# A change to a kernel

A Trainium2 kernel in raw Bass for eight cores. Each change is traced through the code before it is run; then its result is given, and at the end why.

## The inputs

The reference program's inputs, by name, type and shape, before any split over the cores:

~~~text
x: float32 [32, 64, 256]
ctx_2048: float32 [32, 64, 256]
L0_xattn_gamma: float32 [64]
L0_xattn_beta: float32 [64]
L0_xattn_Wq: float32 [512, 64]
L0_xattn_bq: float32 [512]
L0_xattn_Wkv: float32 [1024, 64]
L0_xattn_bkv: float32 [1024]
L0_xattn_Wo: float32 [64, 512]
L0_xattn_bo: float32 [64]
L1_xattn_ln1_w: float32 [256]
L1_xattn_ln1_b: float32 [256]
L1_xattn_ln2_w: float32 [256]
L1_xattn_ln2_b: float32 [256]
L1_xattn_maa_x: float32 [256]
L1_xattn_maa_w: float32 [256]
L1_xattn_maa_k: float32 [256]
L1_xattn_maa_v: float32 [256]
L1_xattn_maa_r: float32 [256]
L1_xattn_maa_g: float32 [256]
L1_xattn_maa_w1: float32 [256, 160]
L1_xattn_maa_w2: float32 [5, 32, 256]
L1_xattn_time_decay: float32 [256]
L1_xattn_decay_w1: float32 [256, 64]
L1_xattn_decay_w2: float32 [64, 256]
L1_xattn_faaaa: float32 [32, 8, 1]
L1_xattn_Wr: float32 [256, 256]
L1_xattn_Wk: float32 [256, 256]
L1_xattn_Wv: float32 [256, 256]
L1_xattn_Wg: float32 [256, 256]
L1_xattn_Wo: float32 [256, 256]
L1_xattn_gn_w: float32 [256]
L1_xattn_gn_b: float32 [256]
L1_xattn_fmaa_k: float32 [256]
L1_xattn_fmaa_r: float32 [256]
L1_xattn_fWk: float32 [256, 256]
L1_xattn_fWr: float32 [256, 256]
L1_xattn_fWv: float32 [256, 256]
~~~

## The kernel

This version passes the check below. Parts that the changes do not touch are left out, as marked.

~~~python
import numpy as np
import concourse.bass as bass
from concourse import mybir
from concourse.alu_op_type import AluOpType as ALU
from contextlib import ExitStack
from typing import Callable, NamedTuple
FP32 = mybir.dt.float32
FR = mybir.dt.float32r
BF16 = mybir.dt.bfloat16
ACT = mybir.ActivationFunctionType
CORES = 8
B_ALL, L, C = 32, 64, 256
B = B_ALL // CORES
P = 128
PAIRS = B // 2
# ... lines 16 to 20 left out
T = B * L
TT = T // P
CT = C // P
HS = 8
MAA = 5
# ... lines 26 to 33 left out
FIELDS = [*[(n, CT) for n in VECTORS],
          ("maa_w1", CT * MAA * MD), ("maa_w2", 4 * C), ("maa_w2g", C), ("decay_w1", CT * DD), ("decay_w2", C),
          *[(n, CT * C) for n in SQUARES],
          ("ones8", P), ("mean8", P), ("centre8", P), ("spread", HS * P), ("gather", HS * P)]
def offsets(fields):
    at, out = 0, {}
    for name, width in fields:
        out[name] = (at, width)
        at += width
    return out, at
OFF, WIDTH = offsets(FIELDS)
OFF0, WIDTH0 = offsets(FIELDS0)
PARTS0 = [0, OFF0["wq"][0], OFF0["wv"][0], WIDTH0]
def build(nc, dram):
    with ExitStack() as es:
        def sb(name, shape, dtype=FP32):
            return es.enter_context(nc.sbuf_tensor(name, shape, dtype))
        def sem(name):
            return es.enter_context(nc.semaphore(name))
        shared = Shared(nc, es, sb, sem)
# ... lines 54 to 82 left out
class Shared:
    def __init__(self, nc, es, sb, sem):
        self.banks = [es.enter_context(nc.psum_tensor(f"bank{b}", [P, 512], FP32)) for b in range(8)]
# ... lines 86 to 94 left out
        self.spread = sb("spread_fr", [P, HS, P], FR)
        self.gn_half = sb("gn_half", [P, 2, CT])
        self.wd = sb("wd", [P, CT, B, L])
        self.a = sb("a", [P, CT * HS, B, L])
        self.xx = sb("xx", [P, CT, T])
# ... lines 100 to 102 left out
    def par(self, name, *dims):
        at, width = OFF[name]
        v = self.params[:, at:at + width]
        return v.rearrange("p (a b) -> p a b", a=dims[0]) if dims else v
    def keep_clock(self, nc, bank, n):
        for _ in range(n):
            nc.tensor.matmul(bank[:, :], self.idle[:, 0:P], self.idle[:, :], start=True, stop=True)
class Norm:
    def __init__(self, sb, sem, name):
# ... lines 112 to 115 left out
        self.xa = sb("xa_" + name, [P, CT, B, L + 1])
        self.sx = sb("sx_" + name, [P, CT, T])
# ... lines 118 to 130 left out
    def inverse_std(self, nc, act, eps, j):
# ... lines 132 to 135 left out
        nc.scalar.activation(self.rstd[:, j:j + 1], self.rstd[:, j:j + 1], ACT.Exp, scale=-0.5)\
            .then_inc(self.rstd_done, 1)
    def normalise(self, nc, dve, X, j):
        dve.wait_ge(self.rstd_done, j + 1)
        nc.vector.tensor_scalar(self.xh[:, j, :], X[:, j, :], self.mom[:, j, 0:1], self.rstd[:, j:j + 1],
                                ALU.subtract, ALU.mult).then_inc(self.normalised, 1)
    def turn(self, nc, pe, banks, ident, tokens):
        for j in tokens:
            pe.wait_ge(self.normalised, j + 1)
            for c in range(CT):
                ins = nc.tensor.transpose(banks[c][:, j * P:(j + 1) * P], self.xh[:, j, c * P:(c + 1) * P],
# ... lines 147 to 149 left out
    def tokens_before(self, c, tokens):
        return by_sample(self.sx[:, c, :])[:, tokens, :], self.xa[:, c, tokens, 0:L], self.xa[:, c, tokens, 1:L + 1]
    def affine(self, nc, act, banks, weight, bias, samples, done=0):
        for c in range(CT):
            act.wait_ge(self.turned, done + c + 1)
            nc.scalar.activation(self.xa[:, c, samples, 1:L + 1], by_sample(banks[c][:, 0:T])[:, samples, :],
                                 ACT.Identity, scale=weight[:, c:c + 1], bias=bias[:, c:c + 1])\
# ... lines 157 to 160 left out
        difference, before, token = self.tokens_before(c, samples)
        nc.vector.tensor_tensor(difference, before, token, ALU.subtract).then_inc(self.diff_done, 1)
def by_sample(t):
    return t.rearrange("p (b l) -> p b l", l=L)
PAIR_SAMPLES = [slice(0, 2), slice(2, 4)]
def low_inputs(nc, dve, shared, pair):
# ... lines 167 to 170 left out
    for c in range(CT):
        dve.wait_ge(N1.diff_done, done + c + 1)
        difference, _, token = N1.tokens_before(c, samples)
        nc.vector.scalar_tensor_tensor(by_sample(shared.xx[:, c, :])[:, samples, :], difference,
                                       shared.par("maa_x")[:, c:c + 1], token, ALU.mult, ALU.add)\
            .then_inc(shared.low_input, 1)
def low_products(nc, pe, shared, pair, low_banks):
    maa_w1 = shared.par("maa_w1", CT)
    for ci in range(CT):
        pe.wait_ge(shared.low_input, CT * pair + ci + 1)
        for bank, cols in zip(low_banks, (slice(0, P), slice(P, P + MD))):
            ins = nc.tensor.matmul(bank, maa_w1[:, ci, cols], shared.xx[:, ci, pair * P:(pair + 1) * P],
# ... lines 183 to 185 left out
def attention(nc, sb, sem, shared, dram):
    banks, X, ident, norm1 = shared.banks, shared.X, shared.ident, shared.norm1
    p0 = sb("params0_sb", [P, WIDTH0])
    def par0(name, *dims):
        at, width = OFF0[name]
        t = p0[:, at:at + width]
# ... lines 192 to 196 left out
    HALF_PAIRS = [(h, copy) for h in range(2) for copy in range(2)]
# ... lines 198 to 200 left out
    spread = sb("spread_sq", [P, PAIRS])
# ... lines 202 to 218 left out
    score_banks = banks[0:3]
    turned = banks[3:5]
    acc = [banks[5][:, s * C:(s + 1) * C] for s in range(2)]
    misc = [banks[6], banks[7]]
    block_mean, block_var = misc[0][:, 0:PAIRS], misc[0][:, PAIRS:2 * PAIRS]
    qk_fold = [b[:, 0:HP * CC].rearrange("p (v c) -> p v c", v=HP) for b in banks[0:2]]
    bias_fold = banks[2][:, 0:2 * HP].rearrange("p (v h) -> p v h", h=2)
    z_fold = [b[:, 0:HP * CC].rearrange("p (v c) -> p v c", v=HP) for b in banks[3:5]]
    def scores(g, h):
        return score_banks[(2 * g + h) % 3]
    def by_head(bank):
        return bank[:, :].rearrange("p (h c) -> p h c", h=H)
    def shape3(bank):
        return bank[:, :].rearrange("p (a n) -> p a n", a=2)
# ... lines 233 to 276 left out
    MISC = [("qq", 0), ("qq", 1), ("qq", 2), ("z", 0), ("qq", 3), ("z", 1),
# ... lines 278 to 291 left out
    def gpsimd(pool):
        pool.wait_ge(loaded0[2], 16)
        nc.gpsimd.tensor_copy(ident[:, :], par0("ident")).then_inc(ident_copied, 1)
        def normalise(g, h):
            s = g % 2
            pool.wait_ge(recip_ready, 2 * g + h + 1)
            for q in range(QT):
                n = 2 * h + q
                row = probs[:, s, h, q, :]
                nc.gpsimd.tensor_scalar(row, row, recip[:, s, n:n + 1], 1.0, ALU.mult, ALU.mult)\
                    .then_inc(norm_ready, 1)
        for g in range(UNITS):
            for h in range(2):
                normalise(g, h)
            if g == UNITS // 2 + 1:
# ... lines 307 to 313 left out
                nc.gpsimd.memset(shared.wd[:, :, :, 0:1], 0.0).then_inc(shared.constants_ready, 1)
                pool.wait_ge(loaded_params, 16)
                at = OFF["gn_w"][0]
                nc.gpsimd.tensor_scalar(shared.gn_half.rearrange("p a c -> p (a c)"),
                                        shared.params[:, at:at + 2 * CT], 0.5, 0.0, ALU.mult, ALU.add)\
                    .then_inc(shared.constants_ready, 1)
            if g > UNITS // 2 and g % 2:
                per_unit = HS // (UNITS // 4)
                first = (g - UNITS // 2) // 2 * per_unit
                for t in range(first, first + per_unit):
                    nc.gpsimd.tensor_copy(shared.spread[:, t, :], shared.par("spread", HS)[:, t, :])\
                        .then_inc(shared.constants_ready, 1)
    def vector(dve):
# ... lines 327 to 339 left out
        nc.vector.tensor_tensor(spread[:, :], offset[:, :], offset[:, :], ALU.mult).then_inc(gn_offsets, 1)
        dve.wait_ge(gn_offsets, 2)
        nc.vector.tensor_tensor(spread[:, :], spread[:, :], var, ALU.add).then_inc(gn_offsets, 1)
        dve.wait_ge(qk_folded, 1)
        nc.vector.tensor_scalar(wqk[:, :, 1, :], qk_fold[1], SCALE, None, ALU.mult).then_inc(wqk_by_dve, 1)
        dve.wait_ge(gn_rstd, 1)
        nc.vector.tensor_scalar(gn_scale[:, :], rstd[:, :], par0("gamma"), None, ALU.mult).then_inc(gn_affine, 1)
        dve.wait_ge(gn_affine, 1)
        nc.vector.tensor_tensor(shift_neg[:, :], gn_scale[:, :], block_mean, ALU.mult).then_inc(gn_affine, 1)
        dve.wait_ge(gn_affine, 2)
        nc.vector.tensor_scalar(gn_shift[:, :], shift_neg[:, :], -1.0, par0("beta"), ALU.mult, ALU.add)\
            .then_inc(gn_affine, 1)
        dve.wait_ge(gn_affine, 3)
        for p in range(PAIRS):
            nc.vector.tensor_scalar(xn[:, p, :], X[:, p, :], gn_scale[:, p:p + 1], gn_shift[:, p:p + 1],
                                    ALU.mult, ALU.add).then_inc(xn_ready, 1)
        dve.wait_ge(bias_folded, 1)
        for h in range(2):
            nc.vector.tensor_scalar(qq_bias[HALF[h], :], bias_fold[HALF[h], :, h], SCALE, None, ALU.mult)\
# ... lines 359 to 404 left out
        for g in range(UNITS):
# ... lines 406 to 422 left out
            if g == 0:
                dve.wait_ge(out_bias_folded, 1)
                nc.vector.tensor_tensor(out_bias[:, :], par0("bo"), banks[5][:, 0:1], ALU.add)\
# ... lines 426 to 437 left out
    def scalar(act):
# ... lines 439 to 446 left out
        nc.scalar.activation(rstd[:, :], rstd[:, :], ACT.Exp, scale=-0.5).then_inc(gn_rstd, 1)
        act.wait_ge(qk_folded, 1)
        nc.scalar.activation(wqk[:, :, 0, :], qk_fold[0], ACT.Copy, scale=SCALE).then_inc(wqk_by_act, 1)
# ... lines 450 to 460 left out
        def take(kind, n):
# ... lines 462 to 466 left out
            else:
                act.wait_ge(z_full, n + 1)
                nc.scalar.copy(z[:, n, 0, :, :], by_head(misc[0])).then_inc(z_by_act, 1)
        def take_pT(g):
# ... lines 471 to 473 left out
            nc.scalar.copy(pT[:, g % 2, 0, :, :], shape3(turned[0])).then_inc(pT_by_act, 1)
# ... lines 475 to 480 left out
        nc.scalar.copy(wz[:, :, 0, :], z_fold[0]).then_inc(wz_by_act, 1)
# ... lines 482 to 501 left out
    def tensor(pe):
# ... lines 503 to 509 left out
        for v in range(HP):
            for h, copy in HALF_PAIRS:
                ins = nc.tensor.matmul(qk_fold[h][HALF[copy], v, :], wq[HALF[h], v, :], wk[HALF[h], v, :],
# ... lines 513 to 515 left out
        nc.tensor.matmul(block_var, block, spread[:, :], start=True, stop=True).then_inc(gn_vars, 1)
# ... lines 517 to 521 left out
        def product(kind, n):
            at = MISC.index((kind, n))
            if at > 0:
                kind_was, n_was = MISC[at - 1]
# ... lines 526 to 572 left out
                    ins = nc.tensor.transpose(turned[h][:, k * C + q * P:k * C + q * P + P],
                                              probs[:, g % 2, h, q, k * P:(k + 1) * P], ident[:, :])
            ins.then_inc(turned_ready, 1)
        def attend(g):
            m, v = divmod(g, HP)
            if g == 0:
                pe.wait_ge(out_bias_ready, 1)
            if v == 0:
                pe.wait_ge(z_by_act, m + 1)
                pe.wait_ge(z_by_dve, m + 1)
                if m > 0:
                    pe.wait_ge(residual_added, m)
            pe.wait_ge(pT_by_act, g + 1)
            pe.wait_ge(pT_by_dve, g + 1)
            for k in range(QT):
                for h in range(2):
                    ins = nc.tensor.matmul(acc[m % 2][HALF[h]], z[:, m, k, 2 * v + h, :], pT[:, g % 2, h, k, :],
                                           start=v == 0 and k == 0, stop=v == HP - 1 and k == QT - 1,
                                           skip_group_check=True)
            ins.then_inc(attended, 1)
        product("qq", 0)
        product("qq", 1)
        score(0)
        product("qq", 2)
        pe.wait_ge(loaded0[2], 16)
        for v in range(HP):
            for h, copy in HALF_PAIRS:
                ins = nc.tensor.matmul(z_fold[h][HALF[copy], v, :], wv[HALF[h], v, :], wo[HALF[h], v, :],
                                       start=True, stop=True)
        ins.then_inc(z_folded, 1)
        for v in range(HP):
            for rows in HALF:
                ins = nc.tensor.matmul(banks[5][rows, 0:1], wo[:, v, :], bv[:, v:v + 1],
                                       start=v == 0, stop=v == HP - 1, skip_group_check=True)
        ins.then_inc(out_bias_folded, 1)
        score(1)
        product("z", 0)
        pe.wait_ge(ident_copied, 1)
        for g in range(UNITS):
            m, v = divmod(g, HP)
            if g + 2 < UNITS:
                score(g + 2)
            if g in IN_SLOT:
                product(*IN_SLOT[g])
            turn(g, 0)
            turn(g, 1)
            if g == 0:
                product("qq", 3)
            if g > 0:
                attend(g - 1)
            if m == B - 1 and v == 0:
                pe.wait_ge(z_by_act, B)
                pe.wait_ge(z_by_dve, B)
                norm1.turn(nc, pe, misc, ident, [0])
        attend(UNITS - 1)
        low_products(nc, pe, shared, 0, low_banks_of(shared, 0))
        shared.keep_clock(nc, banks[0], 7)
    return Layer(sync, gpsimd, vector, scalar, tensor)
def low_banks_of(shared, pair):
    one, two = ((6, 7), (4, 5))[pair]
    return shared.banks[one][:, 0:P], shared.banks[two][0:MD, 0:P]
def rwkv(nc, sb, sem, shared, dram):
    par, banks, X, ident = shared.par, shared.banks, shared.X, shared.ident
    N1, N2, wd, a = shared.norm1, shared.norm2, shared.wd, shared.a
    ones8, mean8, centre8 = par("ones8"), par("mean8"), par("centre8")
    gather = par("gather", HS)
    maa_w1, maa_w2, maa_w2g = par("maa_w1", CT), par("maa_w2", 4), par("maa_w2g")
    decay_w1, decay_w2 = par("decay_w1", CT), par("decay_w2")
    W = {n: par(n, CT) for n in SQUARES}
    vec = {n: par(n) for n in VECTORS}
    low1 = sb("low1", [P, T])
    low2 = sb("low2", [MD, T])
    xj = [sb(f"xj{j}", [P, CT, T]) for j in range(MAA)]
    dh = sb("dh", [DD, T])
    we = sb("we", [P, CT, T])
    r, k, v1, g, uk, own, yd, sq, rstd = (
        sb(n, [P, CT, T]) for n in ("r", "k", "v1", "g", "uk", "own", "yd", "sq", "group_rstd"))
    vhi, vlo = (sb(n, [P, CT, T], FR) for n in ("vhi", "vlo"))
    RING = 6
    LAG = 3
# ... lines 653 to 665 stand in the diff
             "key_relu", "key_squared", "receptance_product", "receptance_tanh", "value_product", "value_gated",
             "output_ready", "stored"]
    S = {n: sem("l1_" + n) for n in names}
    decay_low = banks[6][0:DD, 0:T]
    bank = [bank[:, 0:T] for bank in banks]
    turn1 = y = [bank[0], bank[1]]
    turn2 = [[bank[0], bank[1]], [bank[7], bank[6]]]
    mix_banks = [[bank[2], bank[3]], [bank[0], bank[1]], [bank[2], bank[3]], [bank[0], bank[1]], [bank[0], bank[1]]]
    MIX_BEFORE = {2: 0, 3: 1, 4: 3}
    HALVES = [slice(0, P), slice(P, T)]
# ... lines 676 to 684 stand in the diff
    MIX = ("w", "k", "v", "r", "g")
    SRC = {"w": 0, "k": 1, "v": 2, "r": 3, "g": 4}
    MIXED_BY_POOL = ("k", "r")
# ... lines 688 to 693 stand in the diff
        by_dve = n in RS_BY_DVE
        engine.wait_ge(S["rs_by_dve" if by_dve else "rs_by_pool"], count(n, by_dve))
    def wait_mixed(engine, name):
        by_pool = name in MIXED_BY_POOL
        own = [m for m in MIX if (m in MIXED_BY_POOL) == by_pool]
        engine.wait_ge(S["mixed_by_pool" if by_pool else "mixed_by_dve"], own.index(name) + 1)
    def tiles_by_sample(t):
        return t.rearrange("p c (b l) -> p c b l", b=B)
    def sync(sp):
        for b in range(TT):
            sp.wait_ge(S["output_ready"], sum(1 for piece in VALUES if piece[0] <= b))
            sp.dma_start(dram["out_dram"][b], X[:, b, :]).then_inc(S["stored"], 16)
        sp.wait_ge(S["stored"], 16 * TT)
    def gpsimd(pool):
        for name in MIXED_BY_POOL:
# ... lines 709 to 715 stand in the diff
            if n == 0 or t == 0:
                pool.wait_ge(S["r_taken"], c + 1)
            if n >= RING:
                pool.wait_ge(S["rs_summed"], n - RING + 1)
            nc.gpsimd.tensor_tensor(rs[:, n % RING, :], r[:, c, :], s[:, n % RING, :], ALU.mult)\
                .then_inc(S["rs_by_pool"], 1)
    def vector(dve):
        def mixed(dst, N, weight, c, done, samples):
            nc.vector.scalar_tensor_tensor(by_sample(dst[:, c, :])[:, samples, :],
                                           by_sample(N.sx[:, c, :])[:, samples, :],
                                           vec[weight][:, c:c + 1], N.xa[:, c, samples, 1:L + 1],
                                           ALU.mult, ALU.add).then_inc(done, 1)
        dve.wait_ge(shared.constants_ready, 3 + HS)
        for c in range(CT):
            dve.wait_ge(N1.turned, CT + c + 1)
            nc.vector.tensor_scalar(N1.xa[:, c, PAIR_SAMPLES[1], 1:L + 1], by_sample(turn1[c][:, P:T]),
                                    vec["ln1_w"][:, c:c + 1], vec["ln1_b"][:, c:c + 1], ALU.mult, ALU.add)\
                .then_inc(N1.affine_done, 1)
        low_inputs(nc, dve, shared, 1)
        def add_token(name):
            dve.wait_ge(S["mix_difference"], mix_count(MIX.index(name)))
            x = tiles_by_sample(xj[SRC[name]][:, :, :])
            nc.vector.tensor_tensor(x, x, N1.xa[:, :, :, 1:L + 1], ALU.add).then_inc(S["mixed_by_dve"], 1)
        def mix_difference(i, c, half=None):
            name = MIX[i]
            tokens = slice(0, T) if half is None else HALVES[half]
            dve.wait_ge(S["mix_product"], mix_count(i, c, 0 if half == 0 else 1))
            nc.vector.scalar_tensor_tensor(xj[SRC[name]][:, c, tokens], mix_banks[i][c][:, tokens],
                                           vec["maa_" + name][:, c:c + 1], N1.sx[:, c, tokens],
                                           ALU.add, ALU.mult).then_inc(S["mix_difference"], 1)
        def mix_in(i, half=None):
            for c in range(CT):
                mix_difference(i, c, half)
            if MIX[i] not in MIXED_BY_POOL and half != 0:
                add_token(MIX[i])
        for i in range(2):
            mix_in(i, 0)
        for i in range(2):
            mix_in(i, 1)
        for i in range(2, MAA - 1):
            mix_in(i)
        def v_low(c):
            dve.wait_ge(S["v_high"], c + 1)
            nc.vector.tensor_tensor(vlo[:, c, :], v_bank[c], vhi[:, c, :].bitcast(FP32), ALU.subtract)\
                .then_inc(S["v_low"], 1)
        def ruk(c):
            dve.wait_ge(S["r_taken"], c + 1)
            nc.vector.scalar_tensor_tensor(uk[:, c, :], k[:, c, :], vec["faaaa"][:, c:c + 1], r[:, c, :],
                                           ALU.mult, ALU.mult).then_inc(S["ruk_ready"], 1)
        def own_part(c):
            dve.wait_ge(S["ruk_summed"], c + 1)
            dve.wait_ge(S["v_taken"], c + 1)
            nc.vector.tensor_tensor(own[:, c, :], ruk_bank[c], v1[:, c, :], ALU.mult).then_inc(S["own_ready"], 1)
        def gate(c):
# ... lines 770 to 775 stand in the diff
            if n >= RING:
                dve.wait_ge(S["rs_summed"], n - RING + 1)
            nc.vector.tensor_tensor(rs[:, n % RING, :], r[:, c, :], s[:, n % RING, :], ALU.mult)\
                .then_inc(S["rs_by_dve"], 1)
        def step(n):
# ... lines 781 to 795 stand in the diff
            if part == 0:
                dve.wait_ge(S["group_rstd"], c + 1)
                nc.vector.scalar_tensor_tensor(yd[:, c, :], y[c], shared.gn_half[:, 0, c:c + 1],
                                               rstd[:, c, :], ALU.mult, ALU.mult).then_inc(S["scaled"], 1)
            if part == 1:
                dve.wait_ge(S["scaled"], c + 1)
                dve.wait_ge(S["gate_ready"], c + 1)
# ... lines 803 to 811 stand in the diff
                products_with_r(n)
            for between in BETWEEN.get(n, ()):
                between()
        for c in range(CT):
            gate(c)
        for c in range(CT):
            for part in range(2):
                group_norm(c, part)
        def residual(b):
            dve.wait_ge(S["output_product"], b + 1)
            nc.vector.tensor_tensor(X[:, b, :], output_bank[b], X[:, b, :], ALU.add)\
                .then_inc(S["residual_added"], 1)
        residual(0)
        dve.wait_ge(S["residual_added"], 1)
        N2.moments(nc, dve, X, 0)
        residual(1)
        N2.normalise(nc, dve, X, 0)
        dve.wait_ge(S["residual_added"], 2)
        N2.moments(nc, dve, X, 1)
        dve.wait_ge(N2.turned, 2)
        nc.vector.tensor_scalar(N2.xa[:, 1, PAIR_SAMPLES[0], 1:L + 1], by_sample(turn2[0][1][:, 0:P]),
                                vec["ln2_w"][:, 1:2], vec["ln2_b"][:, 1:2], ALU.mult, ALU.add)\
            .then_inc(S["affine_by_dve"], 1)
        def difference(b):
            dve.wait_ge(N2.affine_done, 1 if b == 0 else 1 + CT)
            if b == 0:
                dve.wait_ge(S["affine_by_dve"], 1)
                dve.wait_ge(N2.state_in, 1)
            samples = PAIR_SAMPLES[b]
            nc.vector.tensor_tensor(tiles_by_sample(N2.sx[:, :, :])[:, :, samples, :],
                                    N2.xa[:, :, samples, 0:L], N2.xa[:, :, samples, 1:L + 1],
                                    ALU.subtract).then_inc(N2.diff_done, 1)
        def mixes_of(b):
            dve.wait_ge(N2.diff_done, b + 1)
            for dst, weight, done in ((fk, "fmaa_k", S["key_input"]), (fr, "fmaa_r", S["receptance_input"])):
                for c in range(CT):
                    mixed(dst, N2, weight, c, done, PAIR_SAMPLES[b])
        difference(0)
        N2.normalise(nc, dve, X, 1)
        mixes_of(0)
        difference(1)
        mixes_of(1)
        for b in range(TT):
            dve.wait_ge(S["key_relu"], b + 1)
            nc.vector.tensor_tensor(kk[:, b, :], kk[:, b, :], kk[:, b, :], ALU.mult).then_inc(S["key_squared"], 1)
        def gate_value(n):
            b, cols, bank_cols = VALUES[n]
            dve.wait_ge(S["value_product"], n + 1)
            dve.wait_ge(S["receptance_tanh"], b + 1)
            nc.vector.scalar_tensor_tensor(rr[:, b, cols], rr[:, b, cols], 1.0, bank_cols, ALU.add, ALU.mult)\
                .then_inc(S["value_gated"], 1)
        def add_value(n):
            b, cols, _ = VALUES[n]
            dve.wait_ge(S["value_gated"], n + 1)
            nc.vector.scalar_tensor_tensor(X[:, b, cols], rr[:, b, cols], 0.5, X[:, b, cols], ALU.mult, ALU.add)\
                .then_inc(S["output_ready"], 1)
        gate_value(0)
        add_value(0)
        for part in (gate_value, add_value):
            for n in range(1, len(VALUES)):
                part(n)
    def scalar(act):
        act.preload_act_table(ACT.Tanh)
        for pair in range(PAIRS):
            for n, (low, bank) in enumerate(zip((low1, low2), low_banks_of(shared, pair))):
                act.wait_ge(shared.low_product, 2 * pair + n + 1)
                nc.scalar.activation(low[:, pair * P:(pair + 1) * P], bank, ACT.Tanh).then_inc(S["low_tanh"], 1)
        act.wait_ge(S["decay_low"], 1)
        nc.scalar.activation(dh[:, :], decay_low, ACT.Tanh).then_inc(S["decay_tanh"], 1)
        def take(name, c):
            to, bank = {"k": (k, k_bank), "r": (r, r_bank), "v": (v1, v_bank)}[name]
            act.wait_ge(S[name + "_product"], c + 1)
            if name == "v":
                act.wait_ge(S["v_low"], c + 1)
            nc.scalar.copy(to[:, c, :], bank[c]).then_inc(S[name + "_taken"], 1)
        def take_high_v(c):
            act.wait_ge(S["v_product"], c + 1)
            nc.scalar.copy(vhi[:, c, :], v_bank[c]).then_inc(S["v_high"], 1)
        def decay(c):
            act.wait_ge(S["decay_product"], c + 1)
            nc.scalar.activation(we[:, c, :], decay_bank[c], ACT.Exp, bias=vec["time_decay"][:, c:c + 1])\
                .then_inc(S["decay_rate"], 1)
# ... lines 894 to 912 stand in the diff
            if c == 0:
                act.preload_act_table_set("natural_log_exp_and_others")
            act.wait_ge(S["group_var"], c + 1)
            nc.scalar.activation(rstd[:, c, :], var_bank[c], ACT.Ln, bias=shared.eps[:, 0:1])\
                .then_inc(S["group_log"], 1)
            act.wait_ge(S["group_log"], c + 1)
            nc.scalar.activation(rstd[:, c, :], rstd[:, c, :], ACT.Exp, scale=-0.5).then_inc(S["group_rstd"], 1)
        def affine(b, c):
            act.wait_ge(N2.turned, CT * b + c + 1)
            nc.scalar.activation(N2.xa[:, c, PAIR_SAMPLES[b], 1:L + 1],
                                 by_sample(turn2[b][c][:, b * P:(b + 1) * P]), ACT.Identity,
                                 scale=vec["ln2_w"][:, c:c + 1], bias=vec["ln2_b"][:, c:c + 1])\
                .then_inc(N2.affine_done, 1)
        N2.inverse_std(nc, act, shared.eps, 0)
        affine(0, 0)
        N2.inverse_std(nc, act, shared.eps, 1)
        for c in range(CT):
            affine(1, c)
        act.preload_act_table(ACT.Tanh)
        for b in range(TT):
            act.wait_ge(S["key_product"], b + 1)
            nc.scalar.activation(kk[:, b, :], key_bank[b], ACT.Relu).then_inc(S["key_relu"], 1)
        for b in range(TT):
            act.wait_ge(S["receptance_product"], b + 1)
            nc.scalar.activation(rr[:, b, :], receptance_bank[b], ACT.Tanh, scale=0.5)\
                .then_inc(S["receptance_tanh"], 1)
    def tensor(pe):
        def product(bank, w, src, cols):
            for ci in range(CT):
                ins = nc.tensor.matmul(bank, w[:, ci, cols], src[:, ci, :], start=ci == 0, stop=ci == CT - 1)
            return ins
        def tile(c):
            return slice(c * P, (c + 1) * P)
        N1.turn(nc, pe, turn1, ident, [1])
        def mix(i, half=None):
            j = SRC[MIX[i]]
            tokens = slice(0, T) if half is None else HALVES[half]
            w, src = (maa_w2g[0:MD], low2) if j == 4 else (maa_w2[:, j], low1)
            pe.wait_ge(S["low_tanh"], 1 if half == 0 else 4 if j == 4 else 3)
            for c in range(CT):
                if half == 1:
                    pe.wait_ge(S["mix_difference"], mix_count(i, c, 0))
                if i in MIX_BEFORE:
                    pe.wait_ge(S["mix_difference"], mix_count(MIX_BEFORE[i], c))
                nc.tensor.matmul(mix_banks[i][c][:, tokens], w[:, tile(c)], src[:, tokens],
                                 start=True, stop=True).then_inc(S["mix_product"], 1)
        def project(name, c):
            if c == 0:
                wait_mixed(pe, name)
            if name in ("k", "v") and c == 0:
                pe.wait_ge(S["low_tanh"], 2 * PAIRS)
            if (name, c) == ("k", 1):
                pe.wait_ge(S["k_taken"], 1)
            if (name, c) == ("v", 1):
                pe.wait_ge(S["decay_rate"], 1)
            if (name, c) == ("r", 1):
                pe.wait_ge(S["k_taken"], 2)
            to = {"k": k_bank, "v": v_bank, "r": r_bank}[name][c]
            product(to, W["W" + name], xj[SRC[name]], tile(c)).then_inc(S[name + "_product"], 1)
        def project_decay(c):
            if c == 0:
                pe.wait_ge(S["decay_tanh"], 1)
            else:
                pe.wait_ge(S["r_taken"], 1)
            nc.tensor.matmul(decay_bank[c], decay_w2[0:DD, tile(c)], dh[:, :], start=True, stop=True)\
                .then_inc(S["decay_product"], 1)
# ... lines 979 to 1005 stand in the diff
            wait_rs(pe, n)
            if n == 0:
                pe.wait_ge(S["mix_difference"], mix_count(MAA - 1))
            nc.tensor.matmul(y[c], gather[:, t, :], rs[:, n % RING, :], start=t == 0, stop=t == HS - 1)\
                .then_inc(S["rs_summed"], 1)
        def add_own(c):
            pe.wait_ge(S["own_ready"], c + 1)
            nc.tensor.matmul(y[c], centre8, own[:, c, :], start=False, stop=False)
# ... lines 1014 to 1022 stand in the diff
        pe.wait_ge(N1.affine_done, 2 * CT)
        mix(1, 0)
        mix(0, 1)
        mix(1, 1)
        mix(2)
        wait_mixed(pe, "w")
        for ci in range(CT):
            ins = nc.tensor.matmul(decay_low, decay_w1[:, ci, :], xj[SRC["w"]][:, ci, :],
                                   start=ci == 0, stop=ci == CT - 1)
        ins.then_inc(S["decay_low"], 1)
        mix(3)
        project("v", 0)
        project("k", 0)
        project_decay(0)
        for n in range(VRING):
            spread_v(n)
# ... lines 1039 to 1045 stand in the diff
                spread_v(n + VRING)
            for between in BETWEEN.get(n, ()):
                between()
            if n >= LAG:
                sum_rs(n - LAG)
        variance(0)
        add_own(1)
        for n in range(NS - LAG, NS):
            sum_rs(n)
        variance(1)
        def token_product(bank, src, w, done, ready):
            for ci in range(CT):
                pe.wait_ge(ready, ci + 1)
                for b in range(TT):
                    ins = nc.tensor.matmul(bank[b], src[:, ci, b * P:(b + 1) * P], w[:, ci, :],
                                           start=ci == 0, stop=ci == CT - 1)
                    if ci == CT - 1:
                        ins.then_inc(done, 1)
        shared.keep_clock(nc, banks[2], 4)
        token_product(output_bank, yd, W["Wo"], S["output_product"], S["gated"])
        shared.keep_clock(nc, banks[4], 5)
        N2.turn(nc, pe, turn2[0], ident, [0])
        shared.keep_clock(nc, banks[4], 2)
        N2.turn(nc, pe, turn2[1], ident, [1])
        def key(b):
            for c in range(CT):
                for ci in range(CT):
                    if c == 0:
                        pe.wait_ge(S["key_input"], CT * b + ci + 1)
                    ins = nc.tensor.matmul(key_bank[b][:, tile(c)], W["fWk"][:, ci, tile(c)],
                                           fk[:, ci, b * P:(b + 1) * P], start=ci == 0, stop=ci == CT - 1)
            ins.then_inc(S["key_product"], 1)
        def receptance(b):
            pe.wait_ge(S["receptance_input"], CT * (b + 1))
            for ci in range(CT):
                ins = nc.tensor.matmul(receptance_bank[b], fr[:, ci, b * P:(b + 1) * P], W["fWr"][:, ci, :],
                                       start=ci == 0, stop=ci == CT - 1)
            ins.then_inc(S["receptance_product"], 1)
        def value(b, cols, bank_cols):
            pe.wait_ge(S["key_squared"], b + 1)
            for ci in range(CT):
                ins = nc.tensor.matmul(bank_cols, kk[:, b, tile(ci)], W["fWv"][:, ci, cols],
                                       start=ci == 0, stop=ci == CT - 1)
            ins.then_inc(S["value_product"], 1)
        for b in range(TT):
            key(b)
            receptance(b)
        for piece in VALUES:
            value(*piece)
    return Layer(sync, gpsimd, vector, scalar, tensor)
def constants():
    p = np.arange(P)
    head = p[:, None] // HS == p[None, :] // HS
    spread = np.stack([(head & (p[:, None] % HS == t)) for t in range(HS)], 1).astype(np.float32)
    gather = np.stack([(head & (p[None, :] % HS == t)) for t in range(HS)], 1).astype(np.float32)
    gather = gather - head[:, None, :] / np.float32(HS)
    head = head.astype(np.float32)
    return {"ones8": head,
            "mean8": head / np.float32(HS), "centre8": np.eye(P, dtype=np.float32) - head / np.float32(HS),
            "spread": spread.reshape(P, -1), "gather": gather.reshape(P, -1)}
def constants0():
    p = np.arange(P)
    block = (p[:, None] // CC == p[None, :] // CC).astype(np.float32) / np.float32(CC)
    return {"block": block, "ident": np.eye(P, dtype=np.float32)}
def tiles(a):
    return a.reshape(-1, P, a.shape[1]).transpose(1, 0, 2).reshape(P, -1)
def pack0(inputs):
    def l0(name):
        return np.asarray(inputs["L0_xattn_" + name])
    def twice(a):
        return np.concatenate([a, a], 0)
    def by_head(w):
        pairs = w.reshape(HP, 2, CC, -1)
        full = np.zeros((HP, 2, CC, 2, w.shape[1]), w.dtype)
        for h in range(2):
            full[:, h, :, h] = pairs[:, h]
        return tiles(full.reshape(HP * P, -1))
    f = {"wq": tiles(l0("Wq")), "wk": tiles(l0("Wkv")[:HP * P]), "wv": tiles(l0("Wkv")[HP * P:]),
         "bq": by_head(l0("bq")[:, None]), "wo": tiles(np.ascontiguousarray(l0("Wo").T)),
         "bv": l0("bkv")[HP * P:].reshape(HP, P).T,
         "gamma": twice(l0("gamma")[:, None]), "beta": twice(l0("beta")[:, None]), "bo": twice(l0("bo")[:, None]),
         **constants0()}
    return np.ascontiguousarray(np.concatenate([f[name] for name, _ in FIELDS0], 1))
def pack(inputs):
# ... lines 1130 to 1142 left out
    for name in VECTORS:
        f[name] = l1(name).reshape(CT, P).T
    for name in SQUARES:
        f[name] = tiles(l1(name).T)
    return np.ascontiguousarray(np.concatenate([f[name] for name, _ in FIELDS], 1))
def kernel(**inputs):
# ... lines 1149 to 1166 left out
    return np.concatenate([np.asarray(r["out_dram"]).reshape(B, L, C) for r in result.results], 0)
~~~

## The check

Each version is built for the chip and then run in the instruction-level simulator with its race detector on. The run must end, and the outputs must be finite and agree with the reference within bounds. A version can fail by a data race, a semaphore race, a deadlock, NaN or inf, wrong values, a read of memory that it has not written, or a refusal by the build. The simulator fills memory that was never written with NaN and refuses most reads of bytes that still belong to an earlier tile.

## Change 1, to the kernel above

~~~diff
--- before.py
+++ after.py
@@ -653,13 +653,14 @@
     VRING = 2
     s = sb("s", [P, RING, T])
     rs = sb("rs", [P, RING, T])
+    spread_copy = sb("spread_copy", [P, 2, T])
     fk, fr = (sb(n, [P, CT, T]) for n in ("fk", "fr"))
     kk = sb("kk", [P, TT, CT * P])
     rr = sb("rr", [P, TT, C])
     names = ["low_tanh", "mix_product", "mix_difference", "mixed_by_dve", "mixed_by_pool",
              "decay_low", "decay_tanh", "decay_product", "decay_rate", "decay_ready", "k_product", "k_taken",
              "v_product", "v_taken", "v_high", "v_low", "r_product", "r_taken", "ruk_ready", "ruk_summed",
-             "own_ready", "gate_product", "gate_tanh", "gate_ready", "v_spread", "kv_ready", "state_ready",
+             "own_ready", "gate_product", "gate_tanh", "gate_ready", "v_spread", "kv_by_dve", "kv_by_pool", "spread_copied", "decay_placed", "state_ready",
              "rs_by_pool", "rs_by_dve", "rs_summed", "squared", "group_var", "group_log", "group_rstd",
              "scaled", "gated", "output_product", "residual_added", "affine_by_dve",
              "key_input", "receptance_input", "key_product",
@@ -676,9 +677,10 @@
     def mix_count(i, c=CT - 1, half=1):
         return CT * i + c + 1 + (2 * CT if half else 0)
     k_bank, v_bank, decay_bank, r_bank = [bank[7], bank[7]], [bank[4], bank[5]], [bank[5], bank[6]], [bank[6], bank[7]]
-    ruk_bank, gate_bank = [bank[4], bank[4]], [bank[5], bank[6]]
+    ruk_bank, gate_bank = [bank[5], bank[5]], [bank[6], bank[7]]
+    decay_in_psum = [by_sample(banks[4][:, c * T:(c + 1) * T]) for c in range(CT)]
     v_banks = [bank[2], bank[3]]
-    var_bank = [bank[7], bank[4]]
+    var_bank = [banks[5][:, 0:T], banks[5][:, T:2 * T]]
     output_bank = [bank[2], bank[3]]
     key_bank, receptance_bank = [bank[4], bank[5]], [bank[0], bank[1]]
     VALUES = [(0, slice(0, C), bank[2]), (1, slice(0, P), bank[3][:, 0:P]), (1, slice(P, C), bank[4][:, 0:P])]
@@ -688,6 +690,17 @@
     STEPS = [(c, t) for c in range(CT) for t in range(HS)]
     NS = len(STEPS)
     RS_BY_DVE = (NS - 1,)
+    KV_BY_POOL = (3, 6, 9, 12)
+    SPREADS = [0, 1, 3, 2, 4, 6, 5, 7, 9, 8, 10, 12, 11, 13, 14, 15]
+    def spread_bank(n):
+        return v_banks[SPREADS.index(n) % VRING]
+    def kv_before(n):
+        return sum(1 for m in range(n + 1) if m not in KV_BY_POOL)
+    def wait_spread_taken(engine, n):
+        if n in KV_BY_POOL:
+            engine.wait_ge(S["spread_copied"], KV_BY_POOL.index(n) + 1)
+        else:
+            engine.wait_ge(S["kv_by_dve"], kv_before(n))
     def count(step, group):
         return sum(1 for n in range(step + 1) if (n in RS_BY_DVE) == group)
     def wait_rs(engine, n):
@@ -709,7 +722,16 @@
             pool.wait_ge(S["mix_difference"], mix_count(MIX.index(name)))
             x = tiles_by_sample(xj[SRC[name]][:, :, :])
             nc.gpsimd.tensor_tensor(x, x, N1.xa[:, :, :, 1:L + 1], ALU.add).then_inc(S["mixed_by_pool"], 1)
+        def products_with_k(n):
+            c = STEPS[n][0]
+            at = KV_BY_POOL.index(n)
+            pool.wait_ge(S["spread_copied"], at + 1)
+            pool.wait_ge(S["k_taken"], c + 1)
+            nc.gpsimd.tensor_tensor(a[:, n, :, 1:L], by_sample(spread_copy[:, at % 2, :])[:, :, 0:L - 1],
+                                    by_sample(k[:, c, :])[:, :, 0:L - 1], ALU.mult).then_inc(S["kv_by_pool"], 1)
         for n, (c, t) in enumerate(STEPS):
+            if n + 2 in KV_BY_POOL:
+                products_with_k(n + 2)
             if n in RS_BY_DVE:
                 continue
             pool.wait_ge(S["state_ready"], n + 1)
@@ -770,6 +792,10 @@
             dve.wait_ge(S["gate_tanh"], c + 1)
             nc.vector.scalar_tensor_tensor(g[:, c, :], g[:, c, :], 1.0, gate_bank[c], ALU.add, ALU.mult)\
                 .then_inc(S["gate_ready"], 1)
+        def place_decay(c):
+            dve.wait_ge(S["decay_ready"], c + 1)
+            dve.wait_ge(S["v_taken"], 1)
+            nc.vector.tensor_copy(decay_in_psum[c], wd[:, c, :, :]).then_inc(S["decay_placed"], 1)
         def products_with_r(n):
             c = STEPS[n][0]
             dve.wait_ge(S["state_ready"], n + 1)
@@ -781,15 +807,21 @@
             c, t = STEPS[n]
             if t == 0:
                 dve.wait_ge(S["k_taken"], c + 1)
-            dve.wait_ge(S["v_spread"], n + 1)
-            nc.vector.tensor_tensor(a[:, n, :, 1:L], by_sample(v_banks[n % VRING])[:, :, 0:L - 1],
-                                    by_sample(k[:, c, :])[:, :, 0:L - 1], ALU.mult).then_inc(S["kv_ready"], 1)
-            dve.wait_ge(S["kv_ready"], n + 1)
-            if t == 0:
-                dve.wait_ge(S["decay_ready"], c + 1)
+            if n in KV_BY_POOL:
+                dve.wait_ge(S["kv_by_pool"], KV_BY_POOL.index(n) + 1)
+            else:
+                dve.wait_ge(S["v_spread"], SPREADS.index(n) + 1)
+                nc.vector.tensor_tensor(a[:, n, :, 1:L], by_sample(spread_bank(n))[:, :, 0:L - 1],
+                                        by_sample(k[:, c, :])[:, :, 0:L - 1], ALU.mult).then_inc(S["kv_by_dve"], 1)
+                dve.wait_ge(S["kv_by_dve"], kv_before(n))
+            if n == 0:
+                dve.wait_ge(S["decay_ready"], 1)
+            else:
+                dve.wait_ge(S["decay_placed"], c + 1)
             if n >= RING:
                 wait_rs(dve, n - RING)
-            nc.vector.tensor_tensor_scan(s[:, n % RING, :], wd[:, c, :, :].rearrange("p b l -> p (b l)"),
+            factors = wd[:, c, :, :] if n == 0 else decay_in_psum[c]
+            nc.vector.tensor_tensor_scan(s[:, n % RING, :], factors.rearrange("p b l -> p (b l)"),
                                          a[:, n, :, :].rearrange("p b l -> p (b l)"), 0.0,
                                          ALU.mult, ALU.add).then_inc(S["state_ready"], 1)
         def group_norm(c, part):
@@ -803,9 +835,9 @@
                 nc.vector.scalar_tensor_tensor(yd[:, c, :], yd[:, c, :], shared.gn_half[:, 1, c:c + 1],
                                                g[:, c, :], ALU.add, ALU.mult).then_inc(S["gated"], 1)
         v_low(0)
-        BETWEEN = {1: [lambda: mix_difference(MAA - 1, 0)], 2: [lambda: mix_difference(MAA - 1, 1)],
+        BETWEEN = {0: [lambda: place_decay(0)], 1: [lambda: mix_difference(MAA - 1, 0)], 2: [lambda: mix_difference(MAA - 1, 1)],
                    3: [lambda: ruk(0)], 4: [lambda: v_low(1)], 5: [lambda: add_token("g")],
-                   6: [lambda: own_part(0)], 7: [lambda: ruk(1)], 13: [lambda: own_part(1)]}
+                   6: [lambda: place_decay(1)], 7: [lambda: ruk(1)], 8: [lambda: own_part(0)], 13: [lambda: own_part(1)]}
         for n in range(NS):
             step(n)
             if n in RS_BY_DVE:
@@ -894,19 +926,31 @@
             act.wait_ge(S["decay_rate"], c + 1)
             nc.scalar.activation(wd[:, c, :, 1:L], by_sample(we[:, c, :])[:, :, 0:L - 1], ACT.Exp, scale=-1.0)\
                 .then_inc(S["decay_ready"], 1)
+        def copy_spread(n):
+            at = KV_BY_POOL.index(n)
+            act.wait_ge(S["v_spread"], SPREADS.index(n) + 1)
+            if at >= 2:
+                act.wait_ge(S["kv_by_pool"], at - 1)
+            nc.scalar.copy(spread_copy[:, at % 2, :], spread_bank(n)).then_inc(S["spread_copied"], 1)
+        def gate_tanh(c):
+            act.wait_ge(S["gate_product"], c + 1)
+            nc.scalar.activation(g[:, c, :], gate_bank[c], ACT.Tanh, scale=0.5).then_inc(S["gate_tanh"], 1)
         take_high_v(0)
         take("k", 0)
         decay(0)
         take("v", 0)
         take("r", 0)
+        copy_spread(3)
         take("k", 1)
         take_high_v(1)
+        copy_spread(6)
         decay(1)
         take("r", 1)
         take("v", 1)
-        for c in range(CT):
-            act.wait_ge(S["gate_product"], c + 1)
-            nc.scalar.activation(g[:, c, :], gate_bank[c], ACT.Tanh, scale=0.5).then_inc(S["gate_tanh"], 1)
+        copy_spread(9)
+        gate_tanh(0)
+        copy_spread(12)
+        gate_tanh(1)
         for c in range(CT):
             act.wait_ge(S["rs_summed"], (c + 1) * HS)
             nc.scalar.activation(sq[:, c, :], y[c], ACT.Square).then_inc(S["squared"], 1)
@@ -979,27 +1023,27 @@
         def sum_ruk(c):
             pe.wait_ge(S["ruk_ready"], c + 1)
             if c == 0:
-                pe.wait_ge(S["v_taken"], 1)
+                pe.wait_ge(S["v_taken"], 2)
             else:
                 pe.wait_ge(S["own_ready"], 1)
             nc.tensor.matmul(ruk_bank[c], ones8, uk[:, c, :], start=True, stop=True).then_inc(S["ruk_summed"], 1)
         def project_gate(c):
             if c == 0:
                 wait_mixed(pe, "g")
-                pe.wait_ge(S["v_taken"], 2)
+                pe.wait_ge(S["decay_rate"], 2)
             else:
-                pe.wait_ge(S["decay_rate"], 2)
+                pe.wait_ge(S["r_taken"], 2)
             product(gate_bank[c], W["Wg"], xj[SRC["g"]], tile(c)).then_inc(S["gate_product"], 1)
-        def spread_v(n):
+        def spread_v(at):
+            n = SPREADS[at]
             c, t = STEPS[n]
-            if n == 0:
+            if at == 0:
                 pe.wait_ge(S["mix_difference"], mix_count(2))
-            if n >= VRING:
-                pe.wait_ge(S["kv_ready"], n - VRING + 1)
-            if t == 0:
-                pe.wait_ge(S["v_low"], c + 1)
-            nc.tensor.matmul(v_banks[n % VRING], shared.spread[:, t, :], vhi[:, c, :], start=True, stop=False)
-            nc.tensor.matmul(v_banks[n % VRING], shared.spread[:, t, :], vlo[:, c, :], start=False, stop=True)\
+            if at >= VRING:
+                wait_spread_taken(pe, SPREADS[at - VRING])
+            pe.wait_ge(S["v_low"], c + 1)
+            nc.tensor.matmul(spread_bank(n), shared.spread[:, t, :], vhi[:, c, :], start=True, stop=False)
+            nc.tensor.matmul(spread_bank(n), shared.spread[:, t, :], vlo[:, c, :], start=False, stop=True)\
                 .then_inc(S["v_spread"], 1)
         def sum_rs(n):
             c, t = STEPS[n]
@@ -1014,9 +1058,9 @@
         def variance(c):
             pe.wait_ge(S["squared"], c + 1)
             if c == 0:
-                pe.wait_ge(S["r_taken"], 2)
+                pe.wait_ge(S["own_ready"], 2)
             else:
-                pe.wait_ge(S["own_ready"], 2)
+                pe.wait_ge(S["group_log"], 1)
             nc.tensor.matmul(var_bank[c], mean8, sq[:, c, :], start=True, stop=True).then_inc(S["group_var"], 1)
         mix(0, 0)
         low_products(nc, pe, shared, 1, low_banks_of(shared, 1))
@@ -1039,7 +1083,7 @@
         project("r", 0)
         mix(4)
         BETWEEN = {0: [lambda: project("k", 1)], 2: [lambda: project("v", 1)], 3: [lambda: project_decay(1)],
-                   4: [lambda: project("r", 1)], 5: [lambda: sum_ruk(0)], 9: [lambda: sum_ruk(1)],
+                   4: [lambda: project("r", 1)], 6: [lambda: sum_ruk(0)], 10: [lambda: sum_ruk(1)],
                    7: [lambda: project_gate(0)], 10: [lambda: add_own(0)], 11: [lambda: project_gate(1)]}
         for n in range(NS):
             if n + VRING < NS:
~~~

### Trace

1. The diff, hunk by hunk.
 - New SBUF `spread_copy` [P,2,T]. `kv_ready` is split into `kv_by_dve` and `kv_by_pool`, and `spread_copied` and `decay_placed` are added.
 - `ruk_bank` moves to bank 5, `gate_bank` to banks 6 and 7, `var_bank` to halves of bank 5. `decay_in_psum` takes bank 4.
 - `KV_BY_POOL`, `SPREADS` and their helpers are added.
 - GpSimd gets `products_with_k`, called at loop index n for step n+2.
 - VectorE gets `place_decay`. `step` branches on who makes kv, and the scan reads PSUM factors for n > 0.
 - VectorE's BETWEEN gains key 0, key 6 becomes `place_decay(1)`, and `own_part(0)` moves to 8.
 - ScalarE gets `copy_spread` and `gate_tanh`, interleaved with the takes.
 - TensorE gets new waits in `sum_ruk`, `project_gate`, `spread_v` and `variance`. In its BETWEEN, `sum_ruk(0)` moves from 5 to 6 and `sum_ruk(1)` from 9 to 10.

2. Space and names. T = 4·64 = 256, so `spread_copy` adds 2·256·4 = 2048 bytes per partition. The full SBUF total cannot be formed from the printed lines. Four semaphores replace one; the unchanged list around them is partly printed, and the Trainium skill gives 256 per core. All four new names appear in `names`.

3. Spread order. The banks alternate by position: at 0 is n=0 (bank 2), at 1 is n=1 (bank 3), at 2 is n=3 (bank 2), at 3 is n=2 (bank 3), at 4 is n=4 (bank 2), at 5 is n=6 (bank 3).
 Does each reuse wait for its reader? At 2 waits for n=0, `kv_by_dve` ≥ 1. At 3 waits for n=1, ≥ 2. At 4 waits for n=3, `spread_copied` ≥ 1. At 5 waits for n=2, `kv_before(2)` = 3. At 6 (n=5) waits for n=4, `kv_before(4)` = 4. At 8 (n=9) waits for n=5, value 5. The last, at 15 (n=15), waits for SPREADS[13] = 13, `kv_before(13)` = 14 − 4 = 10. VectorE makes its products in rising n, so every count names the right reader.
 At 8 spreads c=1 before n=8. The unconditional `pe.wait_ge(S["v_low"], c + 1)` covers that.

4. `spread_copy` slots. Copies 3, 6, 9, 12 use slots 0, 1, 0, 1. Copy 9 (at=2) waits `kv_by_pool` ≥ 1, copy 12 waits ≥ 2: the previous user of each slot has been read. GpSimd reads after `spread_copied` ≥ at+1 and writes `a[:, n, :, 1:L]`; VectorE scans that after `kv_by_pool` ≥ at+1. All GpSimd operands are SBUF, so its ban on PSUM is respected.

5. Bank 4 as the home of the decay. Can `place_decay(0)` hit another user? `v_bank[0]` is bank 4. ScalarE's read is covered by `dve.wait_ge(S["v_taken"], 1)`, and `take("v", 0)` itself waits for VectorE's `v_low`. The source `wd` is covered by `decay_ready`, and column 0 by the `constants_ready` wait at the head of `vector`. The copy writes fp32, legal in PSUM. The scan has factors in PSUM and `a` in SBUF, so it takes one PSUM tensor. Step 1 waits `decay_placed` ≥ 1, and step 8 waits ≥ 2, placed after step 6. No TensorE write to bank 4 falls within the loop, since ruk has left it. This closes.

6. Banks 5, 6, 7.
 - `sum_ruk(0)` writes bank 5 after `v_taken` ≥ 2, and `take("v",1)` waits for `v_low` 2, so both readers of `v_bank[1]` are done. `decay_bank[0]` was closed by `decay_rate` 1 before `project("v",1)`.
 - `project_gate(0)` writes bank 6 after `decay_rate` 2, whose ScalarE instruction stands behind `take("r",0)`.
 - `project_gate(1)` writes bank 7 after `r_taken` 2.
 - `variance(0)` writes bank 5 after `own_ready` 2, and `variance(1)` waits `group_log` 1, the read of the first half.

7. Could the interleaved ScalarE queue stall early? `copy_spread(3)` needs `v_spread` ≥ 3: TensorE issues at 2 in trip 0, after VectorE's first kv, which needs only `k_taken` 1 and the first spread. `take("k",1)` then follows trip 0's `project("k",1)`, whose wait is `k_taken` 1. `copy_spread(6)` needs `v_spread` ≥ 6, issued in trip 3 after `kv_by_dve` 3. Behind it, `decay(1)` needs trip 3's `project_decay(1)`, `take("r",1)` trip 4's project, `take("v",1)` VectorE's `v_low(1)` after step 4. Step 3 there needs `kv_by_pool` 1, which GpSimd makes at its n=1. Step 6 needs `kv_by_pool` 2, made at GpSimd's n=4 after states 0 to 3. No cycle forms up to trip 6, where `sum_ruk(0)` waits for `v_taken` 2.

8. Middle trips. After step 8 VectorE runs `own_part(0)`, waiting `ruk_summed` ≥ 1, supplied by trip 6. `copy_spread(9)` needs `v_spread` ≥ 9, at 8, issued in trip 6. `copy_spread(12)` needs ≥ 12, at 11, issued in trip 9 once n=8's kv is done; `gate_tanh(0)` before it needs `project_gate(0)`, trip 7, whose `mixed g` comes from VectorE's key 5. These advance.

9. Does `sum_ruk(1)` run in trip 10? The changed TensorE table reads:
 `4: [lambda: project("r", 1)], 6: [lambda: sum_ruk(0)], 10: [lambda: sum_ruk(1)],`
 `7: [lambda: project_gate(0)], 10: [lambda: add_own(0)], 11: [lambda: project_gate(1)]}`
 Key 10 stands twice in one Python dict literal. The later value replaces the earlier, without error, so `BETWEEN[10]` is `[add_own(0)]` alone. Before the change the keys were 9 and 10, which were distinct. No other printed line calls `sum_ruk(1)`.

10. Following the loss. `ruk_summed` is incremented only in `sum_ruk`, so its final value is 1. After step 13 VectorE runs `own_part(1)`: `dve.wait_ge(S["ruk_summed"], c + 1)` with c=1 asks for 2. VectorE stops there, `own_ready` stays at 1, and states 14 and 15 are never made.
 TensorE continues in trips 14 and 15 with `sum_rs(11)` and `sum_rs(12)`, then blocks in `variance(0)` on `own_ready` ≥ 2. GpSimd blocks on `state_ready` ≥ 15. ScalarE passes the first `Square` and blocks on `group_var` 1. SP waits on `output_ready`. Nothing can release them.

11. Weighing. The bank moves, spread order and slot reuse all close, so no race was found on the part that executes. The overwritten dict entry is certain on every schedule and is met before any output is formed. The forecast is a hang, with VectorE waiting for a second `ruk_summed` that no instruction produces.

Verdict before the run: it deadlocks (chance of passing: 2 in 100).

### Result

The version deadlocked.

~~~text
DeadlockException: Deadlock detected!
simulate(): machine quiescent with 37 timeline(s) still parked — deadlock:
  core 0 I-1014: parked on SemWait { wait: SyncWait { sync_type: semaphore, id: 202, ant_name: Some("l1_group_var"), wait_mode: sem_ge_imm, wait_value: Some(1), wait_reg: None }, receive_overhead_ns: 8 }
  core 0 I-1769: parked on SemWait { wait: SyncWait { sync_type: semaphore, id: 188, ant_name: Some("l1_own_ready"), wait_mode: sem_ge_imm, wait_value: Some(2), wait_reg: None }, receive_overhead_ns: 29 }
[cut]
~~~

## Trying a fix

Steps 9 and 10 found this. I-1769, `l1_own_ready` at 2, is the wait in `variance(0)`; I-1014, `l1_group_var` at 1, is ScalarE behind it. The message is cut. One key 10 must hold both calls, in the intended trip; VectorE's table repeats no key.

~~~diff
--- before.py
+++ after.py
@@ -1084,6 +1084,6 @@
         mix(4)
         BETWEEN = {0: [lambda: project("k", 1)], 2: [lambda: project("v", 1)], 3: [lambda: project_decay(1)],
-                   4: [lambda: project("r", 1)], 6: [lambda: sum_ruk(0)], 10: [lambda: sum_ruk(1)],
-                   7: [lambda: project_gate(0)], 10: [lambda: add_own(0)], 11: [lambda: project_gate(1)]}
+                   4: [lambda: project("r", 1)], 6: [lambda: sum_ruk(0)], 7: [lambda: project_gate(0)],
+                   10: [lambda: sum_ruk(1), lambda: add_own(0)], 11: [lambda: project_gate(1)]}
         for n in range(NS):
             if n + VRING < NS:
~~~

`sum_ruk(1)` needs `ruk_ready` 2 after step 7 and `own_ready` 1 after step 8, both reachable before trip 10. It raises `ruk_summed` to 2, so `own_part(1)` raises `own_ready` to 2 and `variance(0)` proceeds. Bank 5 is rewritten only after its reader. `add_own(0)` still precedes `sum_rs(7)`, which closes the group. The tail past the hang is untested, with reuse of banks 4 to 7; by count it is ordered, so a pass is likely. Chance of passing: 88 in 100.

The patched version passed the check.

The run confirms that the dropped call was the fault and that the rest passes in the simulator; the patched version was not run on a chip. The patch cures the fault and gives up no part of the change. "must hold both calls" is too strong: key 9, free in this table, is another place for `sum_ruk(1)`, since its waits need only VectorE's steps up to 8 and `own_part(0)`.

## Why change 1 failed

The rule comes from the code's own language: in a Python dict literal a repeated key keeps only the last value and raises no error. Before the change the two calls stood at keys 9 and 10, which protected them. A chip would be harmed too: the instruction is absent from the program, and the Trainium skill's page "Debugging Trainium Hangs" lists an unsatisfiable semaphore wait as a cause of a hang.

The trace in hindsight. The forecast was right. Step 9 decided it by finding key 10 twice in one literal, and step 10 carried the loss forward to the waits that the message shows. The recount also holds: states 0 to 13 give `state_ready` 14, so GpSimd stops at 15, and TensorE gets through `sum_rs(12)`.

The repair changes only this table, so the passing run of the patched version supports the closings in steps 3 to 8 in the simulator: spread order, `spread_copy` slots, and the moves in banks 4 to 7. The trace named no second fault, and none appeared. Step 2's space sum rested on left-out lines; the patched version was built with the same buffers.

To carry over. When a change moves entries in a schedule table written as a dict literal, look for a repeated key, and check that every callback still has its call and that each semaphore's increments reach the largest value waited for.
